# A change to a kernel

A Trainium2 kernel in raw Bass. Each change is traced through the code before it is run; then its result is given, and at the end why.

## The inputs

From the reference program:

~~~python
kernel_name = 'mk_recurrent_d1_jaxref_r4_34a3f0'
~~~

The reference program's inputs, by name, type and shape:

~~~text
L0_attn_x: float32 [4, 2048, 256]
L0_attn_Wq: float32 [256, 256]
L0_attn_bq: float32 [256]
L0_attn_Wk: float32 [256, 256]
L0_attn_bk: float32 [256]
L0_attn_Wv: float32 [256, 256]
L0_attn_bv: float32 [256]
L0_attn_gamma: float32 [1]
L0_ffn_w_gate: float32 [704, 256]
L0_ffn_w_up: float32 [704, 256]
L0_ffn_w_down: float32 [256, 704]
~~~

## The kernel

This version passes the check below. Parts that the changes do not touch are left out, as marked.

~~~python
from contextlib import ExitStack
import concourse.bass as bass
from concourse import mybir
from concourse.alu_op_type import AluOpType as ALU
ACT = mybir.ActivationFunctionType
AX = mybir.AxisListType
F32 = mybir.dt.float32
F16 = mybir.dt.float16
BF16 = mybir.dt.bfloat16
P = 128
D = 256
I = 704
BATCHES = 4
TOKENS = 2048
ROWS = BATCHES * TOKENS
PAIRS = ROWS // (2 * P)
PB = TOKENS // (2 * P)
BLK = 16
XB = D // BLK
HB = I // BLK
CH = I // 2
CB = CH // BLK
KD = D // P
NCH = 2 * I // P
LOCH = NCH // 2
GUR = 2 * I // P
R0 = (GUR + 1) // 2
RING = 12
TRING = 14
GRING = 10
ENDS = PB - 2
LEADA, LEADB, LEADN, LEADT, LAGH, LAGE = 3, 2, 2, 1, 2, PB + 3
EPS_LN = 1e-5
EPS_SUM = 1e-6
TIE = 1.0 + 2.0 ** -22
BIG = 2.0 ** 22
CUT = 1.5 * BIG
XSCALE = 256.0
WTOP = 1024.0
HTOP = 256.0
MTOP = 1024.0
def build(nc, x, Wq, bq, Wk, bk, Wv, bv, gamma, w_gate, w_up, w_down, out):
    xf = x.rearrange("b c d -> (b c) d").rearrange("(u p j) d -> u p (j d)", p=P, j=2)
    of = out.rearrange("b c d -> (b c) d").rearrange("(u p j) d -> u p (j d)", p=P, j=2)
    with ExitStack() as ctx:
        def sb(name, shape, dt=F32):
            return ctx.enter_context(nc.sbuf_tensor(name, shape, dt))
        def ps(name, shape, dt=F32):
            return ctx.enter_context(nc.psum_tensor(name, shape, dt))
        def sem(name):
            return ctx.enter_context(nc.semaphore(name))
        GU = ps("GU", [P, 2, 2, 512])
        TR = ps("TR", [P, 2, 1024], F16)
        DS = ps("DS", [P, 512])
        G = ps("G", [P, 512])
# ... lines 56 to 68 left out
        bbc = sb("bbc", [P, 2, D])
# ... lines 70 to 123 left out
        t1q, t1k, prod = HLs, As, wqkv
# ... lines 125 to 128 left out
        raw = sb("raw", [P, KD, D])
# ... lines 130 to 155 left out
        DN = I + 64
# ... lines 157 to 166 left out
        S = {n: sem(n) for n in names}
        def wait(eng, name, value):
            if not (isinstance(value, int) and value <= 0):
                eng.wait_ge(S[name], value)
        def wait_apart(eng, name, value):
            eng.wait_ge(S["consts"], 1)
            wait(eng, name, value)
        def ring(t, u, n):
            if isinstance(u, int):
                return t[:, u % n]
            k = t[:, bass.ds(u % n, 1)]
            dims = "b c" if len(t.shape) == 4 else "b c d"
            return k.rearrange(f"p a {dims} -> p (a b) {dims[2:]}")
        def rows(t, u):
            if isinstance(u, int):
                return t[u]
            return t[bass.ds(u.with_bounds(min_val=0, max_val=PAIRS - 1), 1)].rearrange("o p n -> p (o n)")
        def in_order(ap):
            return ap.rearrange("p (n e k) -> p n e k", e=2, k=BLK)
        def paired(ap):
            return ap.rearrange("p (n k e) -> p n k e", k=BLK, e=2)
        def paired_in_order(ap):
            return ap.rearrange("p (n k e) -> p n e k", k=BLK, e=2)
        def per_block(ap):
            return ap.rearrange("p (n e) -> p n e", e=2)
        def spread(ap, blks):
            return ap.rearrange("p (n o e) -> p n o e", o=1, e=2).broadcast_to([P, blks // 2, BLK, 2])
        def spread_in_order(ap, blks):
            return ap.rearrange("p (n e o) -> p n e o", o=1, e=2).broadcast_to([P, blks // 2, 2, BLK])
        ASKS = {(-1, 1, 2): "gram0_first", (0, 0, 1): "gram0_last", (0, 1, 2): "gram1", (1, 1, 0): "turn",
                (2, 0, 0): "t1q", (2, 1, 0): "t1k", (3, 0, 0): "cols", (3, 0, 2): "norms", (3, 1, 2): "raw",
                (4, 0, 2): "tailor", (4, 1, 2): "product", (5, 1, 2): "high_low", (6, 0, 1): "row"}
        ANSWERS = {(0, 1, 0): "gram0", (1, 0, 0): "sums", (1, 0, 1): "gram1", (1, 1, 1): "turn", (2, 0, 2): "t1q",
                   (2, 1, 1): "t1k", (3, 0, 1): "cols", (3, 1, 1): "norms", (4, 0, 1): "raw", (4, 1, 0): "tailor",
                   (5, 0, 1): "product", (6, 0, 0): "high_low", (6, 0, 1): "row"}
        ASKS_END = {(-1, 1, 2): "gram0_first", (0, 0, 0): "gram0_last", (0, 1, 0): "gram1", (1, 0, 1): "turn",
                    (1, 1, 1): "t1q", (2, 0, 0): "t1k", (2, 0, 2): "cols", (2, 1, 1): "norms", (3, 0, 0): "raw",
                    (3, 0, 2): "tailor", (3, 1, 1): "product", (5, 1, 2): "high_low_row"}
        ANSWERS_END = {(0, 0, 2): "gram0", (0, 1, 2): "gram1", (1, 0, 0): "sums", (1, 1, 0): "turn", (1, 1, 2): "t1q",
                       (2, 0, 1): "t1k", (2, 1, 0): "cols", (2, 1, 2): "norms", (3, 0, 1): "raw", (3, 1, 0): "tailor",
                       (3, 1, 2): "product", (5, 1, 2): "high_low_row"}
        def at_step(table, table_end, b, at):
            return (table_end if isinstance(b, int) and b == BATCHES - 1 else table).get(at)
        def own_value(eng, value, low, high):
            r = eng.alloc_register()
            eng.reg_add(r, value, 0)
            return eng.snap(r, min_val=low, max_val=high)
        def drive(eng, iteration):
            for p in range(-LEADT, PB + 4):
                iteration(p, p % 2, 0, p - PB + 3)
            with eng.Fori(1, BATCHES - 1) as b:
                for i in range(4, PB + 4):
                    iteration(b * PB + i, i % 2, b, i - PB + 3)
            for p in range(3 * PB + 4, PAIRS + 1):
                iteration(p, p % 2, BATCHES - 1, p - 4 * PB + 3)
            for p in range(PAIRS + 1, PAIRS + LAGE + 1):
                iteration(p, p % 2, BATCHES - 1, p - 4 * PB + 3, tail=True, h_at=p if p == PAIRS + 1 else None)
        def active(p, tail, h_at):
            if tail:
                on = dict.fromkeys(("xf", "xa", "xb", "xn", "xt", "m", "mb"), False)
                return on | dict(h=h_at is not None, e=p - LAGE < PAIRS, o=True)
            if isinstance(p, int):
                has = lambda u: 0 <= u < PAIRS
                return dict(xf=has(p + LEADA + 1), xa=has(p + LEADA), xb=has(p + LEADB), xn=has(p + LEADN), xt=has(p + LEADT), m=has(p), mb=has(p - 1),
                            h=has(p - LAGH), e=has(p - LAGE), o=has(p - LAGE - 1))
            return dict.fromkeys(("xf", "xa", "xb", "xn", "xt", "m", "mb", "h", "e", "o"), True)
        def at_end(p):
            return isinstance(p, int) and p - LAGE - 1 >= PAIRS - ENDS
        def end_row(p):
            return xend[p - (LAGE + 1) - (PAIRS - ENDS)]
        def pending(p):
            before = active(p - 1, False, None)
            return before["e"] and before["m"]
        def s_bank(k, j, m_on):
            return DS[:, D:2 * D] if m_on else GU[:, j, k, 0:D]
        def w_units():
            out_ = []
            for r0, r1 in ((0, R0), (R0, GUR)):
                out_.append((wraw[:, r0 * D:r1 * D], [paired(gun[q][:, r0 * D:r1 * D]) for q in range(2)], (r1 - r0) * XB))
            off = [0, 64]
            both = [wn[:, 2 * GUR * D + 2 * q * DN:2 * GUR * D + 2 * (q + 1) * DN]
                    .rearrange("p (n i) -> p n i", n=2)[:, :, off[q]:off[q] + I] for q in range(2)]
            out_.append((draw, both, 4 * CB))
            return out_
        def gate_up_copies(r):
            wview = wgu[:, :, :, :, :].rearrange("p q k m n -> p (q k) m n")
            tv = GU[:, r % 2, 0, :].rearrange("p (c n) -> p c n", c=4)
            b0, b1 = 8 * r, 8 * r + 8
            while b0 < b1:
                e = min(b1, (b0 // CB + 1) * CB)
                yield (wview[:, :, b0 // CB, b0 % CB * BLK:(b0 % CB + e - b0) * BLK],
                       tv[:, :, (b0 - 8 * r) * BLK:(e - 8 * r) * BLK])
                b0 = e
        def down_slots(p, j):
            n = 2 * p + j if isinstance(p, int) else -1
            return list(enumerate(down_groups()))[2 * n:2 * n + 2] if 0 <= n < len(down_groups()) // 2 else []
        def down_groups():
            total = NCH + LOCH + 1
            return [(n, c0, min(8, total - c0)) for n in range(2) for c0 in range(0, total, 8)]
        def down_columns(n, c):
            if c < 6:
                return dn[0][n][:, c * P:(c + 1) * P]
            if c < NCH:
                return dn[0][n][:, c * P - I:(c + 1) * P - I]
            return dn[1][n][:, (c - NCH) * P:(c - NCH + 1) * P]
        block = ctx.enter_context(nc.Block())
        @block.sync
        def _(sp):
            wr = wraw.rearrange("p (r d) -> p r d", d=D)
            def load_x(u, k):
                wait(sp, "xs_done", u - 1)
                sp.dma_start(xin[:, k].rearrange("p j d -> p (j d)"), rows(xf, u)).then_inc(S[f"x_in{k}"], 16)
            load_x(0, 0)
            sp.dma_start(wr[:, 0:5, :], w_gate[0:640].rearrange("(r p) d -> p r d", p=P)).then_inc(S["w_in0"], 16)
            sp.dma_start(wr[0:64, 5, :], w_gate[640:704]).then_inc(S["w_in0"], 16)
            sp.dma_start(wr[64:128, 5, :], w_up[0:64]).then_inc(S["w_in0"], 16)
            sp.dma_start(wr[:, 6:11, :], w_up[64:704].rearrange("(r p) d -> p r d", p=P)).then_inc(S["w_in1"], 16)
            load_x(1, 1)
            sp.dma_start(draw.rearrange("p (n i) -> p n i", n=2),
                         w_down.rearrange("(n p) i -> p n i", p=P)).then_inc(S["w_in2"], 16)
            sp.dma_start(wqkv[:, 0], Wq.rearrange("(k p) d -> p k d", p=P)).then_inc(S["small_w"], 16)
            sp.dma_start(wqkv[:, 1], Wk.rearrange("(k p) d -> p k d", p=P)).then_inc(S["small_w"], 16)
            sp.dma_start(wvx[:, :, 0:D], Wv.rearrange("(k p) d -> p k d", p=P)).then_inc(S["small_w"], 16)
            sp.dma_start(brow[:, 0], bq.rearrange("(o d) -> o d", o=1)).then_inc(S["small_w"], 16)
            sp.dma_start(brow[:, 1], bk.rearrange("(o d) -> o d", o=1)).then_inc(S["small_w"], 16)
            sp.dma_start(bbc[:, 0], bq.rearrange("(o d) -> o d", o=1).broadcast_to([P, D])).then_inc(S["small_w"], 16)
            sp.dma_start(bbc[:, 1], bk.rearrange("(o d) -> o d", o=1).broadcast_to([P, D])).then_inc(S["small_w"], 16)
            sp.dma_start(gam[:, :], gamma.rearrange("(o d) -> o d", o=1).broadcast_to([P, 1])).then_inc(S["small_w"], 16)
            for k in range(KD):
                sp.dma_start(bcol[:, k:k + 1], bq[k * P:(k + 1) * P].rearrange("(p o) -> p o", o=1)).then_inc(S["small_w"], 16)
                sp.dma_start(bcol[:, 2 + k:3 + k], bk[k * P:(k + 1) * P].rearrange("(p o) -> p o", o=1)).then_inc(S["small_w"], 16)
                sp.dma_start(wvx[:, k, D:D + 1], bv[k * P:(k + 1) * P].rearrange("(p o) -> p o", o=1)).then_inc(S["small_w"], 16)
            load_x(2, 0)
            def iteration(p, k, b=0, i=-1, tail=False, h_at=None):
                on = active(p, tail, h_at)
                if on["xf"]:
                    load_x(p + LEADA + 1, (k + LEADA + 1) % 2)
                if isinstance(p, int) and p == PAIRS - 1:
                    for name, value in (("xs_done", PAIRS), ("xlo", PAIRS), ("xt_d", PAIRS), ("xg_d", PAIRS)):
                        sp.wait_ge(S[name], value)
                    for z in range(ENDS):
                        sp.dma_start(xend[z], rows(xf, PAIRS - ENDS + z)).then_inc(S["xend_in"], 16)
                if on["e"] and not (isinstance(p, int) and p - LAGE >= PAIRS - ENDS):
                    ke = (k + LAGE) % 2
                    sp.dma_start(xe[:, ke], rows(xf, p - LAGE)).then_inc(S[f"xe_in{ke}"], 16)
                if on["o"]:
                    e = p - LAGE - 1
                    wait(sp, "o_d", e + 1)
                    ko = (k + LAGE + 1) % 2
                    sp.dma_start(rows(of, e), end_row(p) if at_end(p) else o[:, ko]).then_inc(S[f"out_d{ko}"], 16)
            drive(sp, iteration)
            sp.wait_ge(S["out_d0"], 8 * PAIRS)
            sp.wait_ge(S["out_d1"], 8 * PAIRS)
        @block.gpsimd
        def _(pool):
            g = nc.gpsimd
            g.memset(id16[:, :], 0.0).then_inc(S["consts"], 1)
            g.memset(id32[:, :], 0.0).then_inc(S["consts"], 1)
            g.memset(half[:, :], -0.5).then_inc(S["consts"], 1)
            pool.wait_ge(S["consts"], 3)
            g.affine_select(out=id16[:, :], in_=id16[:, :], compare_op=ALU.not_equal, fill=1.0, base=0,
                            pattern=[[-1, P]], channel_multiplier=1).then_inc(S["consts"], 1)
            g.affine_select(out=id32[:, :], in_=id32[:, :], compare_op=ALU.not_equal, fill=1.0, base=0,
                            pattern=[[-1, P]], channel_multiplier=1).then_inc(S["consts"], 1)
            pool.wait_ge(S["ones"], 1)
            def w_divide(z):
                src, _, blks = w_units()[z]
                pool.wait_ge(S["wrrd"], z + 1)
                if z == 2:
                    pool.wait_ge(S["wgd"], 1)
                g.tensor_tensor(paired_in_order(w_t[z][:, 0:blks * BLK]), in_order(src),
                                spread_in_order(wrr[:, 96 * z:96 * z + blks], blks), ALU.mult).then_inc(S["wtd"], 1)
            def x_rstd(p):
                u = p + LEADA
                wait(pool, "var_e", u + 1)
                wait(pool, "xs_done", u)
                g.tensor_tensor(rs[:, :], ve[:, :], half[:, 0:2], ALU.pow).then_inc(S["rstd"], 1)
                wait(pool, "rstd", u + 1)
                wait(pool, "var_m", u + 1)
                g.tensor_tensor(x_shift[:, :], nm[:, :], rs[:, :], ALU.mult).then_inc(S["nb_d"], 1)
            def x_low(p, k):
                u, q = p + LEADA, (k + LEADA) % 2
                wait(pool, "xhi", u + 1)
                slot = ring(xnat, u, RING)
                g.tensor_tensor(slot[:, :, D:2 * D], xs[:, q], slot[:, :, 0:D], ALU.subtract).then_inc(S["xlo"], 1)
            def x_divide(p, k):
                u, q = p + LEADA, (k + LEADA) % 2
                wait(pool, "xrr_d", u + 1)
                wait(pool, "xg_d", u)
                g.tensor_tensor(paired_in_order(xt[:, :]), in_order(xs[:, q].rearrange("p j d -> p (j d)")),
                                spread_in_order(xrr[:, :], 2 * XB), ALU.mult).then_inc(S["xt_d"], 1)
# ... lines 358 to 360 left out
            w_divide(1)
            pool.wait_ge(S["wmaxd"], 2)
            g.partition_all_reduce(wall[:, :], wmax[:, :], P, bass.bass_isa.ReduceOp.max).then_inc(S["walld"], 1)
            x_divide(-3, 1)
            x_rstd(-2)
# ... lines 366 to 369 left out
            def norm_products(b):
                for z, (t1, wT) in enumerate(((t1q, wqT), (t1k, wkT))):
                    wait(pool, "t1_ev", 2 * b + 2)
                    g.tensor_tensor(prod[:, z], t1[:, :, :], wT[:, :, :], ALU.mult).then_inc(S["prod1"], 1)
                    wait(pool, "prod1", 2 * b + z + 1)
                    g.tensor_tensor(prod[:, z, 0], prod[:, z, 0], prod[:, z, 1], ALU.add).then_inc(S["prod_d"], 1)
            def iteration(p, k, b=0, i=-1, tail=False, h_at=None):
                on = active(p, tail, h_at)
                if i == 3:
                    wait(pool, "gram_d", 2 * b + 2)
                if on["mb"]:
                    u, q = p - 1, (k + 1) % 2
                    wait(pool, "hrr_d", u + 1)
                    wait(pool, "hg_d", u)
                    g.tensor_tensor(paired(ht[:, 0:2 * I]), paired(h[:, q]), spread(hrr[:, q], 4 * CB),
                                    ALU.mult).then_inc(S["ht_d"], 1)
                last_batch = isinstance(b, int) and b == BATCHES - 1
                if on["xa"]:
                    x_low(p, k)
                    x_divide(p, k)
                if on["o"]:
                    e, ko = p - LAGE - 1, (k + LAGE + 1) % 2
                    wait(pool, "y_d", 2 * e + 2)
                    if at_end(p):
                        pool.wait_ge(S["xend_in"], 16 * ENDS)
                        g.tensor_tensor(end_row(p), y[:, ko], end_row(p), ALU.add).then_inc(S["o_d"], 1)
                    else:
                        wait(pool, f"xe_in{ko}", 8 * (e - ko) + 16)
                        wait(pool, f"out_d{ko}", 8 * (e - ko))
                        g.tensor_tensor(o[:, ko], y[:, ko], xe[:, ko], ALU.add).then_inc(S["o_d"], 1)
                if on["xf"]:
                    x_rstd(p + 1)
                if i == 2:
                    norm_products(b)
                if i == (2 if last_batch else 3):
                    wait(pool, "nrm2", b + 1)
                    g.tensor_tensor(inv[:, :], nrm[:, :], half[:, :], ALU.pow).then_inc(S["inv_d"], 1)
                if i == (3 if last_batch else 5):
                    wait_apart(pool, "mtop_d", b + 1)
                    g.partition_all_reduce(mall[:, :], mtop[:, :], P, bass.bass_isa.ReduceOp.max).then_inc(S["mall_d"], 1)
            drive(pool, iteration)
        @block.scalar
        def _(act):
            a = nc.scalar
            def w_abs(z):
                _, _, blks = w_units()[z]
                act.wait_ge(S["wtd"], z + 1)
                if z == 2:
                    act.wait_ge(S["wgd"], 1)
                a.activation(w_T[z][:, 0:blks * BLK], w_t[z][:, 0:blks * BLK], ACT.Abs, scale=BIG).then_inc(S["wTd"], 1)
            def gate_up_out(r):
                act.wait_ge(S["w_tr"], r + 1)
                for dst, src in gate_up_copies(r):
                    last = a.copy(dst, src)
                last.then_inc(S["w_ev"], 1)
            def attention_weights_out():
                for i, dst in enumerate((wqT, wkT)):
                    act.wait_ge(S["a_tr"], i + 1)
                    a.copy(dst[:, :, :], G[:, :].rearrange("p (k n) -> p k n", k=KD)).then_inc(S["a_ev"], 1)
                act.wait_ge(S["wvs_mm"], 1)
                a.copy(wvs[:, :], G[:, 0:D + 2]).then_inc(S["wvs_ev"], 1)
            def silu(p, j, c):
                n = 4 * p + 2 * j + c
                wait(act, "gu_d", n + 1)
                wait(act, "h_d", n - 1)
                if isinstance(n, int) and n == 0:
                    act.wait_ge(S["wkapd"], 1)
                a.activation(sil[:, c], GU[:, c, 0, 0:CH], ACT.Silu, scale=wkap[:, 0:1]).then_inc(S["sil_d"], 1)
            def hidden_out(p, j):
                n = 2 * (p - LAGH) + j
                wait(act, "down_d", n - 1)
                wait(act, "hA_tr", n + 1)
                a.copy(hqT[:, j, 0:6], TR[:, j, 0:6 * P].rearrange("p (c m) -> p c m", m=P)).then_inc(S["hA_ev"], 1)
                wait(act, "hB_tr", n + 1)
                a.copy(hqT[:, j, 6:NCH], TR[:, 1 - j, 0:5 * P].rearrange("p (c m) -> p c m", m=P)).then_inc(S["hB_ev"], 1)
            def xn_out(u, at, j, done):
                rows_ = ring(xnT, u, TRING)[:, j].rearrange("p (z m) t -> p z m t", m=KD)
                from_ = TR[:, j, 512:1024].rearrange("p (z m t) -> p z m t", z=2, m=KD)
                for m in range(KD):
                    last = a.activation(rows_[:, :, m], from_[:, :, m], ACT.Copy, accum_out=xsum[:, m, at + j:at + j + 1])
                last.then_inc(S[done], 1)
# ... lines 451 to 463 left out
            def g_out(p, k, j, e_on):
                u = p - LAGH
                wait(act, "down_d", 2 * u + j + 1)
                if e_on:
                    wait(act, "y_d", 2 * (p - LAGE))
                a.activation(ring(gring, u, GRING)[:, j], DS[:, 0:D], ACT.Silu,
                             scale=hun[:, (k - LAGH) % 2, j:j + 1]).then_inc(S["g_d"], 1)
            def x_abs(p, k):
                u = p + LEADB
                wait(act, "xt_d", u + 1)
                wait(act, "xg_d", u)
                a.activation(xT[:, :], xt[:, :], ACT.Abs, scale=BIG).then_inc(S["xT_d"], 1)
            def h_abs(p):
                wait(act, "ht_d", p)
                wait(act, "hg_d", p - 1)
                a.activation(hT[:, 0:2 * I], ht[:, 0:2 * I], ACT.Abs, scale=BIG).then_inc(S["hT_d"], 1)
# ... lines 480 to 504 left out
            def down_out(p, j):
                for i, (n, c0, nc_) in down_slots(p, j):
                    act.wait_ge(S["w_tr"], GUR + i + 1)
                    a.copy(wdT[:, c0:c0 + nc_, n * P:(n + 1) * P],
                           TR[:, (i + j) % 2, 0:nc_ * P].rearrange("p (c m) -> p c m", m=P)).then_inc(S["w_ev"], 1)
            def iteration(p, k, b=0, i=-1, tail=False, h_at=None):
                on = active(p, tail, h_at)
                h_p = p if h_at is None else h_at
                if i == 3:
                    wait(act, "gram_d", 2 * b + 2)
                if on["xa"]:
                    x_norm(p, k)
                if on["m"]:
                    silu(p, 0, 0)
                down_out(p, 0)
                if on["h"]:
                    hidden_out(h_p, 0)
                if on["xb"]:
                    x_abs(p, k)
                if on["m"]:
                    silu(p, 0, 1)
                if on["mb"]:
                    h_abs(p)
                if on["xt"]:
                    rows_out(p, k, 0, on["xn"], on["e"], b, i)
                if on["h"]:
                    g_out(h_p, k, 0, on["e"])
                if on["m"]:
                    silu(p, 1, 0)
                down_out(p, 1)
                if on["h"]:
                    hidden_out(h_p, 1)
                if on["m"]:
                    silu(p, 1, 1)
                if on["xt"]:
                    rows_out(p, k, 1, on["xn"], on["e"], b, i)
                if on["h"]:
                    g_out(h_p, k, 1, on["e"])
# ... lines 543 to 547 left out
        def _(dve):
# ... lines 549 to 560 left out
            def x_front(p, k):
                u, q = p + LEADA, (k + LEADA) % 2
                dve.wait_ge(S[f"x_in{q}"], 8 * (u - q) + 16)
                for j in range(2):
                    v.bn_stats(st[:, j], xin[:, q, j]).then_inc(S["stats"], 1)
            def x_var(p, part):
                u = p + LEADA
                if part == 0:
                    for j in range(2):
                        v.bn_aggr(mv[:, j], st[:, j]).then_inc(S["aggr"], 1)
                if part == 1:
                    wait(dve, "aggr", 2 * u + 2)
                    wait(dve, "nb_d", u)
                    v.tensor_scalar(nm[:, :], mv[:, :, 0], -1.0, None, ALU.mult).then_inc(S["var_m"], 1)
                    v.tensor_scalar(ve[:, :], mv[:, :, 1], EPS_LN, 1.0 / XSCALE ** 2, ALU.add, ALU.mult).then_inc(S["var_e"], 1)
            def x_scales(p, k, part):
                u, q = p + LEADA, (k + LEADA) % 2
                if part == 0:
                    wait(dve, "xs_done", u + 1)
                    v.tensor_reduce(xam[:, :], xs[:, q].rearrange("p j (b k) -> p (j b) k", b=XB), AX.X, ALU.max, apply_absolute_value=True).then_inc(S["xamax"], 1)
                if part == 1:
                    wait(dve, "xamax", u + 1)
                    v.tensor_scalar(xss[:, q], xam[:, :], TIE / 6.0, 1e-12 * XSCALE, ALU.mult, ALU.max).then_inc(S["xss_d"], 1)
                if part == 2:
                    wait(dve, "xss_d", u + 1)
                    wait(dve, "xt_d", u)
                    v.reciprocal(xrr[:, :], xss[:, q]).then_inc(S["xrr_d"], 1)
                    v.tensor_scalar(xs1[:, q], xss[:, q], -1.0, None, ALU.mult).then_inc(S["xs1_d"], 1)
                if part == 3:
                    wait(dve, "xs1_d", u + 1)
                    v.scalar_tensor_tensor(xs2[:, q], xss[:, q], -1.0, xs1[:, q], ALU.mult, ALU.subtract).then_inc(S["xs2_d"], 1)
            def x_round(p, k, part):
                u, q = p + LEADB, (k + LEADB) % 2
                if part == 0:
                    wait(dve, "xT_d", u + 1)
                    v.scalar_tensor_tensor(xt[:, :], xT[:, :], CUT, xt[:, :], ALU.max, ALU.add).then_inc(S["xw_d"], 1)
                if part == 1:
                    wait(dve, "xw_d", u + 1)
                    v.scalar_tensor_tensor(xg[:, :], xT[:, :], CUT, xt[:, :], ALU.max, ALU.subtract).then_inc(S["xg_d"], 1)
                if part == 2:
                    wait(dve, "xg_d", u + 1)
# ... lines 602 to 606 left out
            def h_mul(p, k, j, c):
                n = 4 * p + 2 * j + c
                wait(dve, "sil_d", n + 1)
                if j == 0 and c == 0:
                    wait(dve, "ht_d", p - 1)
                v.scalar_tensor_tensor(h[:, k, (2 * j + c) * CH:(2 * j + c + 1) * CH], GU[:, c, 1, 0:CH], wkap[:, 0:1],
                                       sil[:, c], ALU.mult, ALU.mult).then_inc(S["h_d"], 1)
            def h_scales(p, k, part):
                u, q = p, k
                if part == 0:
                    wait(dve, "h_d", 4 * u + 4)
                    v.tensor_reduce(per_block(ham[:, :]), paired_in_order(h[:, q]), AX.X, ALU.max,
                                    apply_absolute_value=True).then_inc(S["ham_d"], 1)
                if part == 1:
                    wait(dve, "ham_d", u + 1)
                    v.tensor_scalar(hss[:, :], ham[:, :], TIE / 6.0, 1e-12, ALU.mult, ALU.max).then_inc(S["hss_d"], 1)
                if part == 2:
                    wait(dve, "hss_d", u + 1)
                    v.reciprocal(hrr[:, q], hss[:, :]).then_inc(S["hrr_d"], 1)
            def h_parts(p, k, part):
                u, q = p - 1, (k + 1) % 2
                if part == 0:
                    v.tensor_reduce(hmx[:, :], hss[:, :].rearrange("p (j b) -> p j b", j=2), AX.X, ALU.max).then_inc(S["hmx_d"], 1)
                if part == 1:
                    wait(dve, "hmx_d", u + 1)
                    v.reciprocal(hbe[:, :], hmx[:, :]).then_inc(S["hbe_d"], 1)
                    wait(dve, "g_d", 2 * (u - 1))
                    v.tensor_scalar(hun[:, q], hmx[:, :], wkap[:, 1:2], None, ALU.mult).then_inc(S["hun_d"], 1)
                if part == 2:
                    wait(dve, "hbe_d", u + 1)
                    v.tensor_tensor(hsp[:, :].rearrange("p (j b) -> p j b", j=2), hss[:, :].rearrange("p (j b) -> p j b", j=2),
                                    hbe[:, :].rearrange("p (j o) -> p j o", o=1).broadcast_to([P, 2, HB]), ALU.mult).then_inc(S["hsp_d"], 1)
                if part == 3:
                    wait(dve, "hsp_d", u + 1)
                    v.tensor_scalar(hs1[:, q], hsp[:, :], -HTOP, None, ALU.mult).then_inc(S["hs1_d"], 1)
                if part == 4:
                    wait(dve, "hs1_d", u + 1)
                    v.scalar_tensor_tensor(hs2[:, q], hsp[:, :], -HTOP, hs1[:, q], ALU.mult, ALU.subtract).then_inc(S["hs2_d"], 1)
            def h_round(p, k, part):
                u, q = p - 1, (k + 1) % 2
                if part == 0:
                    wait(dve, "hT_d", u + 1)
                    v.scalar_tensor_tensor(ht[:, 0:2 * I], hT[:, 0:2 * I], CUT, ht[:, 0:2 * I], ALU.max, ALU.add).then_inc(S["hw_d"], 1)
                if part == 1:
                    wait(dve, "hw_d", u + 1)
                    v.scalar_tensor_tensor(hg[:, 0:2 * I], hT[:, 0:2 * I], CUT, ht[:, 0:2 * I], ALU.max, ALU.subtract).then_inc(S["hg_d"], 1)
                if part >= 2:
                    j = part - 2
# ... lines 655 to 660 left out
            def e_mul(p, k, j, m_on):
                e = p - LAGE
                n = 2 * e + j
                wait(dve, "s_d", n + 1)
                wait(dve, "g_d", n + 1)
                if j == 0:
                    wait(dve, "o_d", e - 1)
                v.scalar_tensor_tensor(y[:, (k + LAGE) % 2, j * D:(j + 1) * D], s_bank(k, j, m_on), unm[:, 0:1],
                                       ring(gring, e, GRING)[:, j], ALU.mult, ALU.mult).then_inc(S["y_d"], 1)
            def answer(b, step):
                down = 1.0 / XSCALE ** 2
                if step in ("gram0", "gram1"):
                    m = int(step == "gram1")
                    wait(dve, "gram_d", 2 * b + m + 1)
                    v.tensor_scalar(HLs[:, m], G[:, D:2 * D], down, None, ALU.mult).then_inc(S["gram_e1"], 1)
                    wait(dve, "gram_e1", 2 * b + m + 1)
                    if m:
# ... lines 678 to 680 left out
                if step == "sums":
                    wait(dve, "x_ev", 2 * ((b + 1) * PB - 1))
                    v.tensor_reduce(ssum[:, :], xsum[:, :, :], AX.X, ALU.add).then_inc(S["sum_rd"], 1)
                    wait(dve, "sum_rd", b + 1)
                    v.tensor_scalar(scol[:, :], ssum[:, :], 1.0 / XSCALE, None, ALU.mult).then_inc(S["sum_ev"], 1)
                if step == "turn":
                    wait(dve, "lh_tr", b + 1)
# ... lines 688 to 713 left out
                if step == "tailor":
# ... lines 715 to 722 left out
                    wait(dve, "den2", b + 1)
                    v.tensor_scalar(den[:, :], den[:, :], float(D), None, ALU.add).then_inc(S["den3"], 1)
                    wait(dve, "den3", b + 1)
                    v.reciprocal(den[:, :], den[:, :]).then_inc(S["den4"], 1)
                    wait(dve, "den4", b + 1)
                    v.tensor_scalar(gt[:, :], den[:, :], gam[:, 0:1], None, ALU.mult).then_inc(S["gt_d"], 1)
                    wait(dve, "gt_d", b + 1)
                    v.tensor_tensor(gi[:, :], gt[:, :], inv[:, 0:2], ALU.mult).then_inc(S["gi_d"], 1)
                    v.tensor_scalar(rt[:, :], gt[:, :], wvs[:, D:D + 1], None, ALU.mult).then_inc(S["rt_d"], 1)
                    for i in range(2):
                        v.scalar_tensor_tensor(mt[:, i, i * P:(i + 1) * P], wvs[:, i * P:(i + 1) * P], gt[:, i:i + 1], id32[:, :],
# ... lines 734 to 737 left out
                if step == "product":
# ... lines 739 to 747 left out
                    wait(dve, "mt_d", 4 * b + 4)
                    v.tensor_reduce(mtop[:, :], mt[:, :, :], AX.XY, ALU.max, apply_absolute_value=True).then_inc(S["mtop_d"], 1)
                if step in ("high_low", "high_low_row"):
                    wait(dve, "mall_d", b + 1)
                    v.tensor_scalar(unm[:, :], mall[:, :], 1.0 / (MTOP * XSCALE), None, ALU.mult).then_inc(S["kap1"], 1)
                    v.reciprocal(kap[:, :], mall[:, :]).then_inc(S["kap1"], 1)
                    wait(dve, "kap1", 2 * b + 2)
                    v.tensor_scalar(kap[:, :], kap[:, :], MTOP, None, ALU.mult).then_inc(S["kap_d"], 1)
                    wait(dve, "kap_d", b + 1)
                    wait(dve, "m_tr", b + 1)
                    gm = G[:, :].rearrange("p (k n) -> p k n", k=KD)
                    v.tensor_scalar(Mx[:, 0], gm, kap[:, 0:1], None, ALU.mult).then_inc(S["mhi_d"], 1)
                    wait(dve, "mhi_d", b + 1)
                    v.scalar_tensor_tensor(Mx[:, 1], gm, kap[:, 0:1], Mx[:, 0], ALU.mult, ALU.subtract).then_inc(S["mats"], 1)
                if step in ("row", "high_low_row"):
                    wait(dve, "r_tr", b + 1)
                    v.tensor_scalar(Rx[0:1, :], G[0:1, 0:D], kap[0:1, 0:1], None, ALU.mult).then_inc(S["rhi_d"], 1)
                    wait(dve, "rhi_d", b + 1)
                    v.scalar_tensor_tensor(Rx[32:33, :], G[0:1, 0:D], kap[0:1, 0:1], Rx[0:1, :], ALU.mult,
                                           ALU.subtract).then_inc(S["mats"], 1)
            def w_scales(z):
                src, _, blks = w_units()[z]
                own = slice(96 * z, 96 * z + blks)
                dve.wait_ge(S[f"w_in{z}"], 48 if z == 0 else 16)
                v.tensor_reduce(wam[:, own], src.rearrange("p (b k) -> p b k", k=BLK),
                                AX.X, ALU.max, apply_absolute_value=True).then_inc(S["wamax"], 1)
                dve.wait_ge(S["wamax"], z + 1)
                v.tensor_scalar(wss[:, own], wam[:, own], TIE / 6.0, 1e-12, ALU.mult, ALU.max).then_inc(S["wssd"], 1)
                dve.wait_ge(S["wssd"], z + 1)
                v.reciprocal(wrr[:, own], wss[:, own]).then_inc(S["wrrd"], 1)
            def w_largest():
                for m, own in enumerate((slice(0, GUR * XB), slice(192, 192 + 4 * CB))):
                    v.tensor_reduce(wmax[:, m:m + 1], wam[:, own], AX.X, ALU.max).then_inc(S["wmaxd"], 1)
            def w_parts():
                dve.wait_ge(S["walld"], 1)
                v.tensor_scalar(wbeta[:, :], wall[:, :], 6e-12, 1.0 / WTOP, ALU.max, ALU.mult).then_inc(S["wbet"], 1)
                dve.wait_ge(S["wbet"], 1)
                v.tensor_scalar(wkap[:, 0:1], wbeta[:, 0:1], 1.0 / (XSCALE * TIE * TIE), None, ALU.mult).then_inc(S["wkapd"], 1)
                v.tensor_scalar(wkap[:, 1:2], wbeta[:, 1:2], 1.0 / (HTOP * TIE * TIE), None, ALU.mult).then_inc(S["bpre"], 1)
                v.reciprocal(wall[:, :], wbeta[:, :]).then_inc(S["wbet"], 1)
                dve.wait_ge(S["wbet"], 2)
# ... lines 789 to 796 left out
            def w_round(z):
                _, _, blks = w_units()[z]
                n = blks * BLK
                dve.wait_ge(S["wTd"], z + 1)
                v.scalar_tensor_tensor(w_t[z][:, 0:n], w_T[z][:, 0:n], CUT, w_t[z][:, 0:n], ALU.max, ALU.add).then_inc(S["wwd"], 1)
                dve.wait_ge(S["wwd"], z + 1)
                if z == 2:
                    dve.wait_ge(S["wlod"], 1)
                v.scalar_tensor_tensor(w_g[z][:, 0:n], w_T[z][:, 0:n], CUT, w_t[z][:, 0:n], ALU.max, ALU.subtract).then_inc(S["wgd"], 1)
            def gate_up_out(r):
                dve.wait_ge(S["w_tr"], r + 1)
                for dst, src in gate_up_copies(r):
                    last = v.tensor_copy(dst, src)
                last.then_inc(S["wd_ev"], 1)
            def w_scaled(z):
                _, dst, blks = w_units()[z]
                dve.wait_ge(S["wgd"], z + 1)
                dve.wait_ge(S["ws2d"], z + 1)
                for part, scales, done in ((0, ws1, "whid"), (1, ws2, "wlod")):
                    v.tensor_tensor(dst[part], paired(w_g[z][:, 0:blks * BLK]),
                                    spread(scales[:, 96 * z:96 * z + blks], blks), ALU.mult).then_inc(S[done], 1)
            x_front(-3, 1)
            dve.wait_ge(S["stats"], 2)
            for part in range(2):
                x_var(-3, part)
            w_scales(0)
            w_scales(1)
            for part in range(4):
                x_scales(-3, 1, part)
            w_scales(2)
            w_largest()
            x_front(-2, 0)
            dve.wait_ge(S["stats"], 4)
            for part in range(2):
                x_var(-2, part)
            dve.wait_ge(S["small_w"], 16 * (8 + 3 * KD))
            v.tensor_scalar(bcolc[:, :], bcol[:, :], float(TOKENS), None, ALU.mult).then_inc(S["bpre"], 1)
            v.tensor_scalar(cbq[:, :], brow[:, 0], float(TOKENS), None, ALU.mult).then_inc(S["bpre"], 1)
            w_round(0)
            w_round(1)
            w_parts()
            w_scaled(0)
            w_scaled(1)
            gate_up_out(1)
            for part in range(4):
                x_scales(-2, 0, part)
            gate_up_out(3)
            for part in range(3):
                x_round(-2, 0, part)
            gate_up_out(5)
            x_front(-1, 1)
            dve.wait_ge(S["stats"], 6)
            for part in range(2):
                x_var(-1, part)
            gate_up_out(7)
            gate_up_out(9)
            w_round(2)
# ... lines 854 to 857 left out
            dve.wait_ge(S["bpre"], 8)
            def iteration(p, k, b=0, i=-1, tail=False, h_at=None):
                on = active(p, tail, h_at)
                def attention(j, c):
                    step = at_step(ANSWERS, ANSWERS_END, b, (i, j, c))
                    if step in ("high_low", "high_low_row"):
                        wait(dve, "y_d", 2 * b * PB)
                    if step:
                        answer(b, step)
# ... lines 867 to 911 left out
                if on["e"] and on["m"]:
                    e_mul(p, k, 0, True)
                if on["xb"]:
                    x_round(p, k, 2)
# ... lines 916 to 918 left out
                if on["mb"]:
                    h_round(p, k, 2)
                if on["m"]:
                    h_mul(p, k, 1, 1)
                attention(1, 1)
                if on["mb"]:
                    h_round(p, k, 3)
                if on["m"]:
                    h_scales(p, k, 0)
                if on["e"] and not on["m"]:
                    e_mul(p, k, 1, False)
                attention(1, 2)
                if on["m"]:
                    h_scales(p, k, 1)
                    h_scales(p, k, 2)
            drive(dve, iteration)
        @block.tensor
        def _(pe):
            t = nc.tensor
            pe.wait_ge(S["consts"], 5)
            pe.wait_ge(S["ones"], 2)
            pe.wait_ge(S["small_w"], 16 * (8 + 3 * KD))
            pe.wait_ge(S["bpre"], 3)
            for i in range(2):
                if i:
                    pe.wait_ge(S["a_ev"], i)
                for k in range(KD):
                    for n in range(KD):
                        last = t.transpose(G[:, k * D + n * P:k * D + (n + 1) * P], wqkv[:, i, n, k * P:(k + 1) * P], id32[:, :])
                last.then_inc(S["a_tr"], 1)
            pe.wait_ge(S["a_ev"], 2)
            for m in range(KD):
                last = t.matmul(G[:, 0:D + 2], ones32[:, :], wvx[:, m], start=(m == 0), stop=(m == KD - 1))
            last.then_inc(S["wvs_mm"], 1)
            for r in range(GUR):
                pe.wait_ge(S["whid"], 1 if r < R0 else 2)
                pe.wait_ge(S["wlod"], 1 if r < R0 else 2)
                if r >= 2:
                    pe.wait_ge(S["wd_ev" if r % 2 else "w_ev"], r // 2)
                for q in range(2):
                    for c in range(KD):
                        z = q * KD + c
                        last = t.matmul(GU[:, r % 2, 0, z * P:(z + 1) * P], gun[q][:, r * D + c * P:r * D + (c + 1) * P],
                                        perm16[:, :], start=True, stop=True)
                last.then_inc(S["w_tr"], 1)
            pe.wait_ge(S["bpre"], 8)
# ... lines 965 to 967 left out
            def down_transposes(p, j):
                for i, (n, c0, nc_) in down_slots(p, j):
                    pe.wait_ge(S["whid"], 3)
                    pe.wait_ge(S["wlod"], 3)
                    pe.wait_ge(S["dupd"], 4)
                    pe.wait_ge(S["x_ev"], 2 * (p + LEADT) + j)
                    pe.wait_ge(S["w_ev"], (GUR + 1) // 2 + i - i % 2)
                    for c in range(nc_):
                        last = t.transpose(TR[:, (i + j) % 2, c * P:(c + 1) * P], down_columns(n, c0 + c), id16[:, :])
                    last.then_inc(S["w_tr"], 1)
            def hidden_transposes(p, k, j, c, x_on):
# ... lines 979 to 1001 left out
                for z in (range(6) if c == 0 else range(6, NCH)):
                    zz = z if c == 0 else z - 6
                    last = t.transpose(TR[:, bank, zz * P:(zz + 1) * P], hq[:, q, j, z * P:(z + 1) * P], id16[:, :])
                last.then_inc(S["hA_tr" if c == 0 else "hB_tr"], 1)
            def row_transposes(p, k, j, h_on, n_on):
                u, q = p + LEADT, (k + LEADT) % 2
# ... lines 1008 to 1026 left out
            def norm_transposes(u, j):
                slot = ring(xnat, u, RING)
                for z in range(4):
                    last = t.transpose(TR[:, j, (4 + z) * P:(5 + z) * P], slot[:, j, z * P:(z + 1) * P], id16[:, :])
                return last
            def gate_up(p, k, j, c):
                n = 4 * p + 2 * j + c
                if c == 0:
                    wait(pe, "x_ev", 2 * p + 1 + j)
                wait(pe, "h_d", n - 1)
                terms = [(0, 0), (1, 0), (1, 1)]
                for i, (a_, b_) in enumerate(terms):
                    for kc in range(KD):
                        for m in range(2):
                            last = t.matmul(GU[:, c, m, 0:CH], xqT[:, k, j, 2 * a_ + kc], wgu[:, b_, kc, 2 * m + c],
                                            start=(i == 0 and kc == 0), stop=(i == 2 and kc == KD - 1))
                last.then_inc(S["gu_d"], 1)
            def down_product(p, k, j, m_on):
                n = 2 * (p - LAGH) + j
                wait(pe, "hA_ev", n + 1)
                wait(pe, "hB_ev", n + 1)
                wait(pe, "g_d", n)
                wait(pe, "y_d", 2 * (min(p, PAIRS) if isinstance(p, int) else p) - 2 * LAGE + (j if m_on else 0))
                for z in range(NCH):
                    t.matmul(DS[:, 0:D], hqT[:, j, z], wdT[:, z], start=(z == 0), stop=False)
                for z in range(LOCH + 1):
                    last = t.matmul(DS[:, 0:D], hqT[:, j, LOCH + z], wdT[:, NCH + z], start=False, stop=(z == LOCH))
                last.then_inc(S["down_d"], 1)
            def s_product(p, k, j, b, first, m_on):
                e = p - LAGE
                n = 2 * e + j
                bank = s_bank(k, j, m_on)
                if m_on:
                    wait(pe, "g_d", 2 * (p - LAGH) + j + 1)
                elif p == PAIRS:
                    pe.wait_ge(S["h_d"], 4 * PAIRS)
                else:
                    wait(pe, "y_d", n - 3)
                if first:
                    wait(pe, "mats", 2 * b + 2)
                slot = ring(xnT, e, TRING)
                for i, (a_, b_) in enumerate(((1, 0), (0, 0), (0, 1))):
                    for kc in range(KD):
                        t.matmul(bank, slot[:, j, 2 * a_ + kc], Mx[:, b_, kc], start=(i == 0 and kc == 0), stop=False)
                t.matmul(bank, lift[:, :], Rx[:, :], start=False, stop=True).then_inc(S["s_d"], 1)
            def tile(first, n):
                return ring(xnat, first + n // 2, RING)[:, n % 2]
            def ask(b, step):
                tiles = TOKENS // P
                if step in ("gram0_first", "gram0_last", "gram1"):
                    first = b * PB if isinstance(b, int) else own_value(pe, b * PB, PB, (BATCHES - 2) * PB)
                    m = int(step == "gram1")
                    n0, n1 = {"gram0_first": (0, PB), "gram0_last": (PB, tiles), "gram1": (0, tiles)}[step]
                    wait(pe, "xlo", b * PB + n1 // 2)
                    wait(pe, "xhi", b * PB + n1 // 2)
                    wait(pe, *(("gram_e2", 2 * b + 1) if m else ("mats", 2 * b)))
                    for n in range(n0, n1):
                        x_ = tile(first, n)
                        last = t.matmul(G[:, m * P:2 * D], x_[:, m * P:(m + 1) * P], x_[:, m * P:2 * D],
                                        start=(n == 0), stop=(n == tiles - 1))
                    if n1 == tiles:
                        last.then_inc(S["gram_d"], 1)
                if step == "turn":
                    wait(pe, "gram_e2", 2 * b + 2)
                    for k in range(KD):
                        for c in range(KD):
                            from_ = As if (k, c) == (1, 0) else HLs
                            last = t.transpose(G[:, k * D + c * P:k * D + (c + 1) * P], from_[:, c, k * P:(k + 1) * P], id32[:, :])
                    last.then_inc(S["lh_tr"], 1)
                if step in ("t1q", "t1k"):
                    wT = wqT if step == "t1q" else wkT
                    wait(pe, "G_ev", b + 1)
                    if step == "t1k":
                        wait(pe, "t1_ev", 2 * b + 1)
                    for m in range(KD):
# ... lines 1102 to 1104 left out
                    last.then_inc(S["t1_mm"], 1)
                if step == "cols":
                    wait(pe, "t1_ev", 2 * b + 2)
                    wait(pe, "sum_ev", b + 1)
# ... lines 1109 to 1152 left out
                if step in ("row", "high_low_row"):
# ... lines 1154 to 1156 left out
                    last.then_inc(S["r_tr"], 1)
            def iteration(p, k, b=0, i=-1, tail=False, h_at=None):
                on = active(p, tail, h_at)
                h_p = p if h_at is None else h_at
                def attention(j, c):
                    step = at_step(ASKS, ASKS_END, b, (i, j, c))
                    if step:
                        ask(b, step)
                for j in range(2):
                    if on["m"]:
                        gate_up(p, k, j, 0)
                    if j == 0 and not tail and pending(p):
                        s_product(p - 1, 1 - k, 1, b, False, True)
                    if j == 1 and on["e"] and on["m"]:
                        s_product(p, k, 0, b, i == 6, True)
                    down_transposes(p, j)
                    if on["h"]:
                        hidden_transposes(h_p, k, j, 0, on["xt"])
                        hidden_transposes(h_p, k, j, 1, on["xt"])
                    attention(j, 0)
                    if on["m"]:
                        gate_up(p, k, j, 1)
                    if on["xt"]:
                        row_transposes(p, k, j, on["h"], on["xn"])
                    attention(j, 1)
                    if on["h"]:
                        down_product(h_p, k, j, on["m"])
                    if on["e"] and not on["m"]:
                        s_product(p, k, j, b, i == 6 and j == 0, False)
                    attention(j, 2)
# ... lines 1187 to 1191 left out
_INS = ["L0_attn_x", "L0_attn_Wq", "L0_attn_bq", "L0_attn_Wk", "L0_attn_bk", "L0_attn_Wv", "L0_attn_bv",
        "L0_attn_gamma", "L0_ffn_w_gate", "L0_ffn_w_up", "L0_ffn_w_down"]
_OUT = (4, 2048, 256)
def kernel(**inputs):
# ... lines 1196 to 1200 left out
    for name in _INS:
        a = _np.ascontiguousarray(inputs[name])
        arrays[f"in_{name}"] = a
        args.append(nc.dram_tensor(f"in_{name}", a.shape, mybir.dt.from_np(a.dtype), kind="ExternalInput").ap())
    out = nc.dram_tensor("out_0", _OUT, F32, kind="ExternalOutput").ap()
# ... lines 1206 to 1209 left out
~~~

## The check

Each version is built for the chip and then run in the instruction-level simulator with its race detector on. The run must end, and the outputs must be finite and agree with the reference within bounds. A version can fail by a data race, a semaphore race, a deadlock, NaN or inf, wrong values, a read of memory that it has not written, or a refusal by the build. The simulator fills memory that was never written with NaN and refuses most reads of bytes that still belong to an earlier tile.

## Change 1, to the kernel above

~~~diff
--- before.py
+++ after.py
@@ -199,11 +199,10 @@
         ANSWERS = {(0, 1, 0): "gram0", (1, 0, 0): "sums", (1, 0, 1): "gram1", (1, 1, 1): "turn", (2, 0, 2): "t1q",
                    (2, 1, 1): "t1k", (3, 0, 1): "cols", (3, 1, 1): "norms", (4, 0, 1): "raw", (4, 1, 0): "tailor",
                    (5, 0, 1): "product", (6, 0, 0): "high_low", (6, 0, 1): "row"}
-        ASKS_END = {(-1, 1, 2): "gram0_first", (0, 0, 0): "gram0_last", (0, 1, 0): "gram1", (1, 0, 1): "turn",
-                    (1, 1, 1): "t1q", (2, 0, 0): "t1k", (2, 0, 2): "cols", (2, 1, 1): "norms", (3, 0, 0): "raw",
-                    (3, 0, 2): "tailor", (3, 1, 1): "product", (5, 1, 2): "high_low_row"}
-        ANSWERS_END = {(0, 0, 2): "gram0", (0, 1, 2): "gram1", (1, 0, 0): "sums", (1, 1, 0): "turn", (1, 1, 2): "t1q",
-                       (2, 0, 1): "t1k", (2, 1, 0): "cols", (2, 1, 2): "norms", (3, 0, 1): "raw", (3, 1, 0): "tailor",
+        ASKS_END = {(1, 0, 2): "turn", (1, 1, 1): "t1q", (2, 0, 0): "t1k", (2, 0, 2): "cols", (2, 1, 1): "norms",
+                    (3, 0, 0): "raw", (3, 0, 2): "tailor", (3, 1, 1): "product", (5, 1, 2): "high_low_row"}
+        ANSWERS_END = {(1, 0, 0): "sums", (1, 0, 1): "gram1", (1, 1, 0): "turn", (1, 1, 2): "t1q", (2, 0, 1): "t1k",
+                       (2, 1, 0): "cols", (2, 1, 2): "norms", (3, 0, 1): "raw", (3, 1, 0): "tailor",
                        (3, 1, 2): "product", (5, 1, 2): "high_low_row"}
         def at_step(table, table_end, b, at):
             return (table_end if isinstance(b, int) and b == BATCHES - 1 else table).get(at)
@@ -211,16 +210,20 @@
             r = eng.alloc_register()
             eng.reg_add(r, value, 0)
             return eng.snap(r, min_val=low, max_val=high)
+        def batch_step(p):
+            b = max(0, min(BATCHES - 1, (p - 4) // PB))
+            return b, p - (b + 1) * PB + 3
         def drive(eng, iteration):
             for p in range(-LEADT, PB + 4):
-                iteration(p, p % 2, 0, p - PB + 3)
+                iteration(p, p % 2, *batch_step(p))
             with eng.Fori(1, BATCHES - 1) as b:
                 for i in range(4, PB + 4):
-                    iteration(b * PB + i, i % 2, b, i - PB + 3)
-            for p in range(3 * PB + 4, PAIRS + 1):
-                iteration(p, p % 2, BATCHES - 1, p - 4 * PB + 3)
+                    later, step = batch_step(i)
+                    iteration(b * PB + i, i % 2, b + later, step)
+            for p in range((BATCHES - 1) * PB + 4, PAIRS + 1):
+                iteration(p, p % 2, *batch_step(p))
             for p in range(PAIRS + 1, PAIRS + LAGE + 1):
-                iteration(p, p % 2, BATCHES - 1, p - 4 * PB + 3, tail=True, h_at=p if p == PAIRS + 1 else None)
+                iteration(p, p % 2, *batch_step(p), tail=True, h_at=p if p == PAIRS + 1 else None)
         def active(p, tail, h_at):
             if tail:
                 on = dict.fromkeys(("xf", "xa", "xb", "xn", "xt", "m", "mb"), False)
@@ -289,8 +292,8 @@
             sp.dma_start(wvx[:, :, 0:D], Wv.rearrange("(k p) d -> p k d", p=P)).then_inc(S["small_w"], 16)
             sp.dma_start(brow[:, 0], bq.rearrange("(o d) -> o d", o=1)).then_inc(S["small_w"], 16)
             sp.dma_start(brow[:, 1], bk.rearrange("(o d) -> o d", o=1)).then_inc(S["small_w"], 16)
-            sp.dma_start(bbc[:, 0], bq.rearrange("(o d) -> o d", o=1).broadcast_to([P, D])).then_inc(S["small_w"], 16)
-            sp.dma_start(bbc[:, 1], bk.rearrange("(o d) -> o d", o=1).broadcast_to([P, D])).then_inc(S["small_w"], 16)
+            sp.dma_start(bbc[:, 0], bq.rearrange("(o d) -> o d", o=1).broadcast_to([P, D])).then_inc(S["out_d0"], 16)
+            sp.dma_start(bbc[:, 1], bk.rearrange("(o d) -> o d", o=1).broadcast_to([P, D])).then_inc(S["out_d1"], 16)
             sp.dma_start(gam[:, :], gamma.rearrange("(o d) -> o d", o=1).broadcast_to([P, 1])).then_inc(S["small_w"], 16)
             for k in range(KD):
                 sp.dma_start(bcol[:, k:k + 1], bq[k * P:(k + 1) * P].rearrange("(p o) -> p o", o=1)).then_inc(S["small_w"], 16)
@@ -315,8 +318,8 @@
                     ko = (k + LAGE + 1) % 2
                     sp.dma_start(rows(of, e), end_row(p) if at_end(p) else o[:, ko]).then_inc(S[f"out_d{ko}"], 16)
             drive(sp, iteration)
-            sp.wait_ge(S["out_d0"], 8 * PAIRS)
-            sp.wait_ge(S["out_d1"], 8 * PAIRS)
+            sp.wait_ge(S["out_d0"], 8 * PAIRS + 16)
+            sp.wait_ge(S["out_d1"], 8 * PAIRS + 16)
         @block.gpsimd
         def _(pool):
             g = nc.gpsimd
@@ -395,7 +398,7 @@
                         g.tensor_tensor(end_row(p), y[:, ko], end_row(p), ALU.add).then_inc(S["o_d"], 1)
                     else:
                         wait(pool, f"xe_in{ko}", 8 * (e - ko) + 16)
-                        wait(pool, f"out_d{ko}", 8 * (e - ko))
+                        wait(pool, f"out_d{ko}", 8 * (e - ko) + 16)
                         g.tensor_tensor(o[:, ko], y[:, ko], xe[:, ko], ALU.add).then_inc(S["o_d"], 1)
                 if on["xf"]:
                     x_rstd(p + 1)
@@ -829,7 +832,9 @@
             dve.wait_ge(S["stats"], 4)
             for part in range(2):
                 x_var(-2, part)
-            dve.wait_ge(S["small_w"], 16 * (8 + 3 * KD))
+            dve.wait_ge(S["small_w"], 16 * (6 + 3 * KD))
+            dve.wait_ge(S["out_d0"], 16)
+            dve.wait_ge(S["out_d1"], 16)
             v.tensor_scalar(bcolc[:, :], bcol[:, :], float(TOKENS), None, ALU.mult).then_inc(S["bpre"], 1)
             v.tensor_scalar(cbq[:, :], brow[:, 0], float(TOKENS), None, ALU.mult).then_inc(S["bpre"], 1)
             w_round(0)
@@ -937,7 +942,7 @@
             t = nc.tensor
             pe.wait_ge(S["consts"], 5)
             pe.wait_ge(S["ones"], 2)
-            pe.wait_ge(S["small_w"], 16 * (8 + 3 * KD))
+            pe.wait_ge(S["small_w"], 16 * (6 + 3 * KD))
             pe.wait_ge(S["bpre"], 3)
             for i in range(2):
                 if i:
@@ -1074,7 +1079,7 @@
             def ask(b, step):
                 tiles = TOKENS // P
                 if step in ("gram0_first", "gram0_last", "gram1"):
-                    first = b * PB if isinstance(b, int) else own_value(pe, b * PB, PB, (BATCHES - 2) * PB)
+                    first = b * PB if isinstance(b, int) else own_value(pe, b * PB, PB, (BATCHES - 1) * PB)
                     m = int(step == "gram1")
                     n0, n1 = {"gram0_first": (0, PB), "gram0_last": (PB, tiles), "gram1": (0, tiles)}[step]
                     wait(pe, "xlo", b * PB + n1 // 2)
~~~

### Trace

1. The diff, hunk by hunk.
   - `ASKS_END` loses `gram0_first`, `gram0_last` and `gram1`, and `turn` moves from (1,0,1) to (1,0,2). `ANSWERS_END` loses `gram0`, and `gram1` moves from (0,1,2) to (1,0,1). This touches PSUM bank G, HLs, As, `gram_d`, `gram_e1`, `gram_e2`.
   - `batch_step` is new, and `drive` takes its (b, i) from it on every engine.
   - The two `bbc` loads increment `out_d0` and `out_d1` instead of `small_w`.
   - The final SP waits become `8 * PAIRS + 16`.
   - The Pool wait before `o[:, ko]` is written becomes `8 * (e - ko) + 16`.
   - The DVE `small_w` wait falls by 32, and waits on `out_d0` and `out_d1` at 16 are added.
   - The PE `small_w` wait falls by 32.
   - `own_value` in `ask` gets the upper bound `(BATCHES - 1) * PB`.

2. Constants: PB = 2048/256 = 8, PAIRS = 32, BATCHES = 4, LAGE = 11, LEADT = 1, ENDS = 6, KD = 2, TOKENS // P = 16 tiles per batch.

3. Does `batch_step` shift any batch or step?
   - For p = -1, (p-4)//8 = -1, clamped to 0, and the step is -1-8+3 = -6, equal to the old p-PB+3. For p = 11 it gives b = 0, step 6, as before.
   - In the loop, i = 4 gives `later` = 0 and step -1; i = 11 gives 0 and 6. `b + later` is therefore the loop value plus 0, so b is 1 or 2 at run time and still not an `int`.
   - p = 28 gives 24//8 = 3 and step 28-32+3 = -1. p = 32 gives step 3. p = 43 gives 39//8 = 4, clamped to 3, and step 14.
   - The old expressions give the same numbers, so the iteration sequence is unchanged.

4. Which table serves which batch? `at_step` picks the end table for `isinstance(b, int) and b == BATCHES - 1`. Batch 0 (int 0) and the loop batches use `ASKS` and `ANSWERS`; p = 28 onward uses the end tables. No iteration of batch 2 carries a step belonging to batch 3, because `later` is 0 on all eight trips.

5. The `bbc` semaphores. `small_w` formerly got 2+1+2+2+1 = 8 DMAs plus 3*KD = 6, hence 14; two leave, so 12 remain, and `16 * (6 + 3 * KD)` = 192 is the full count. The Trainium skill's DMA page says that only the full increment means all data has landed, so the separate waits on `out_d0` and `out_d1` at 16 are each exactly one DMA. Could an output store supply that 16 instead? The first store waits `o_d` >= 1, which needs Pool's add, which needs `y_d`, which DVE only raises after these very waits. That closes it.

6. Reuse of `out_d0`/`out_d1` later. At e = 0 Pool waits 0+16, met by the `bbc` load. At e = 2, ko = 0, it waits 32 = 16 + store 0. At e = 25, ko = 1, it waits 8*24+16 = 208 = 16 + 12 stores (e = 1,3,...,23). For e >= 26 the branch is `at_end`. At the end there are 16 stores per parity, 256 + 16 = 272 = `8 * PAIRS + 16`. The counts agree.

7. Does PE need the `bbc` data its shortened wait no longer covers? Printed PE code after that wait reads `wqkv`, `wvx` and `ones32`, plus `bpre` >= 3. The readers of `bbc` are in left-out lines, so nothing is claimed about them; the DVE waits precede all its later instructions.

8. `own_value` bounds. It runs only where b is not an int, so b*PB is 8 or 16, inside both [8,16] and [8,24]. The use is `ring(xnat, first + n // 2, RING)`, reduced modulo 12, so a looser top bound does not widen the slot range.

9. The grams of batch 3. Who increments `gram_d`? In `ask`, `if n1 == tiles: last.then_inc(S["gram_d"], 1)`: `gram0_last` (n1 = 16) and `gram1` (n1 = 16) do, `gram0_first` (n1 = 8) does not. That is 2 per batch. Batch 0 takes it to 2, loop b = 1 to 4, loop b = 2 to 6. For batch 3 the keys of the new `ASKS_END` begin at (1,0,2) `turn`; no gram key remains.

10. Who waits for more than 6?
    - DVE at p = 30, i = 1, (1,0,1) finds `gram1` in `ANSWERS_END` and runs `wait(dve, "gram_d", 2 * b + m + 1)` with b = 3, m = 1, that is `gram_d` >= 8.
    - PE at p = 30 reaches (1,0,2) `turn`: `wait(pe, "gram_e2", 2 * b + 2)`, that is 8.
    - ACT and Pool at i == 3 (p = 32) wait `gram_d` >= 2*3+2 = 8.

11. Can something else raise `gram_d` to 8? The printed increments are those in `ask`. `answer`, `hidden_transposes` and `row_transposes` are partly left out and unaltered; before the change `ASKS_END` supplied exactly two increments for batch 3, which is the number the `2 * b + 2` waits ask for, matching the rate of every earlier batch. Even if the left-out answer lines raise `gram_e2`, they come behind the DVE wait on `gram_d`. So `gram_d` stays at 6 and DVE stops at p = 30.

12. Does stopped DVE then stop the rest? `gram_e2` belongs to DVE's answer side (its increment is on left-out lines); the one `gram1` answer for batch 3 cannot begin. PE's `turn` wait at 8 has no `gram0` answer either, as that key is gone. PE stops, ACT runs out of `h_d`/`gu_d` progress, Pool lacks `y_d` and `hrr_d`, and SP waits `o_d`. Every queue holds at an unmet wait.

13. Could another failure come earlier? For p below 30 the schedule of batches 0 to 2 is identical (steps 3 and 4), and the semaphore shift balances (steps 5 and 6). At p = 28 and 29 the change only removes work. Moving `turn` later by one slot matters only after the stop.

14. Weighing: the sole fault found is certain on every schedule. Batch 3's gram matmuls are never issued while four engines still wait for their counts. The forecast is a deadlock around p = 30, with no output values to judge; the remaining doubt is a gram request hidden in left-out lines.

Verdict before the run: it deadlocks (chance of passing: 3 in 100).

### Result

The version deadlocked.

~~~text
DeadlockException: Deadlock detected!
simulate(): machine quiescent with 22 timeline(s) still parked — deadlock:
  core 0 I-10637: parked on SemWait { wait: SyncWait { sync_type: semaphore, id: 189, ant_name: Some("gram_e2"), wait_mode: sem_ge_imm, wait_value: Some(8), wait_reg: None }, receive_overhead_ns: 29 }
  core 0 I-274: parked on SemWait { wait: SyncWait { sync_type: semaphore, id: 157, ant_name: Some("o_d"), wait_mode: sem_ge_imm, wait_value: Some(20), wait_reg: None }, receive_overhead_ns: 0 }
  core 0 I-2829: parked on SemWait { wait: SyncWait { sync_type: semaphore, id: 131, ant_name: Some("gu_d"), wait_mode: sem_ge_imm, wait_value: Some(123), wait_reg: None }, receive_overhead_ns: 4 }
  core 0 I-5173: parked on SemWait { wait: SyncWait { sync_type: semaphore, id: 187, ant_name: Some("gram_d"), wait_mode: sem_ge_imm, wait_value: Some(8), wait_reg: None }, receive_overhead_ns: 7 }
[cut]
~~~

## Trying a fix

Steps 9 and 10 found this fault. The message fits: `gram_d` at 8 is DVE's batch-3 `gram1` answer, and `gram_e2` at 8 is PE's `turn`. `gu_d` at 123 and `o_d` at 20 follow. Batch 3 needs three gram asks and a `gram0` answer; the ordinary slots suit the moved steps.

~~~diff
--- before.py
+++ after.py
@@ -200,7 +200,8 @@
                    (2, 1, 1): "t1k", (3, 0, 1): "cols", (3, 1, 1): "norms", (4, 0, 1): "raw", (4, 1, 0): "tailor",
                    (5, 0, 1): "product", (6, 0, 0): "high_low", (6, 0, 1): "row"}
-        ASKS_END = {(1, 0, 2): "turn", (1, 1, 1): "t1q", (2, 0, 0): "t1k", (2, 0, 2): "cols", (2, 1, 1): "norms",
+        ASKS_END = {(-1, 1, 2): "gram0_first", (0, 0, 1): "gram0_last", (0, 1, 2): "gram1",
+                    (1, 0, 2): "turn", (1, 1, 1): "t1q", (2, 0, 0): "t1k", (2, 0, 2): "cols", (2, 1, 1): "norms",
                     (3, 0, 0): "raw", (3, 0, 2): "tailor", (3, 1, 1): "product", (5, 1, 2): "high_low_row"}
-        ANSWERS_END = {(1, 0, 0): "sums", (1, 0, 1): "gram1", (1, 1, 0): "turn", (1, 1, 2): "t1q", (2, 0, 1): "t1k",
+        ANSWERS_END = {(0, 1, 0): "gram0", (1, 0, 0): "sums", (1, 0, 1): "gram1", (1, 1, 0): "turn", (1, 1, 2): "t1q", (2, 0, 1): "t1k",
                        (2, 1, 0): "cols", (2, 1, 2): "norms", (3, 0, 1): "raw", (3, 1, 0): "tailor",
                        (3, 1, 2): "product", (5, 1, 2): "high_low_row"}
~~~

The asks bring `gram_d` to 8, and both answers should bring `gram_e2` to 8 before `turn`. All four restored slots are those batches 0 to 2 use, with `sums` and `gram1` after them in the same order. The stopped run already had DVE at its `gram1` answer while PE stood at `turn`, so no circular wait is expected there. The remaining risk is a later fault that the deadlock hid, such as an unseen reader of `bbc` or a late hazard on G. Chance of passing: 88 in 100.

The patched version passed the check.

The run confirms that the four restored entries suffice for the check; the patched version was not run on a chip. They cure the fault: batch 3's gram matmuls and its `gram0` answer are issued again. Of the change, only the removal of these four entries is taken back: `turn` stays at (1, 0, 2) and the `gram1` answer at (1, 0, 1). The old slots for `gram0_last` (0, 0, 0) and `gram1` (0, 1, 0) are not restored. The printed tables show no other place to mend.

## Why change 1 failed

The deciding rule comes from the code: a `ge` wait on a semaphore that is raised by 1 at a time needs as many increments as its value, and `ask` gives `gram_d` two per batch only if `gram0_last` and `gram1` both have a key. Before the change `ASKS_END` and `ANSWERS_END` paired every gram request with its answer. A chip would hang too (not run); the Trainium skill's hang page lists unsatisfiable semaphore waits as a cause.

The trace in hindsight. The forecast before the first run was right. Steps 9 to 11 decided it, and they hold. Recounted: 12 `small_w` loads make 192, 208 is 16 plus 12 stores, and 272 is 16 plus 16 stores. Steps 7 and 11 rested partly on left-out lines: readers of `bbc`, and any further increment of `gram_d`. The increment of `gram_e2`, on which step 12 and the fix rest, is on left-out lines too; that each gram answer raises it by one is read from the waits. The result settles the second doubt, since `gram_d` never reached 8. The patched version keeps the `bbc` semaphore hunks, `batch_step` and the `own_value` bound, so the simulator finds no fault in those there.

To carry over. When a schedule table of producer requests is edited beside the table of consumer answers, count per batch the increments that the remaining requests and answers issue, and compare them with every wait value on those semaphores, in the tables' steps and outside them (here also the `gram_d` waits of ACT and Pool at `i == 3`).
